# A change to a kernel

A Trainium2 kernel in raw Bass. Each change is traced through the code before it is run; then its result is given, and at the end why.

## The inputs

From the reference program:

~~~python
kernel_name = 'mk_decoder_preln_d1_seqx_r8_7b2801'
~~~

The reference program's inputs, by name, type and shape:

~~~text
x: float32 [128, 64, 128]
ctx_1024: float32 [128, 64, 128]
L0_attn_Wq: float32 [128, 128]
L0_attn_Wk: float32 [8, 128]
L0_attn_Wv: float32 [8, 128]
L0_xattn_Wi0: float32 [512, 256]
L0_xattn_Wh0: float32 [512, 128]
L0_xattn_bi0: float32 [512]
L0_xattn_bh0: float32 [512]
L0_xattn_Wi1: float32 [512, 128]
L0_xattn_Wh1: float32 [512, 128]
L0_xattn_bi1: float32 [512]
L0_xattn_bh1: float32 [512]
L0_xattn_Wq: float32 [128, 128]
L0_xattn_Wo: float32 [128, 256]
L0_xattn_bo: float32 [128]
L0_ffn_router_W: float32 [128, 8]
L0_ffn_router_b: float32 [8]
L0_ffn_W1: float32 [8, 128, 512]
L0_ffn_b1: float32 [8, 512]
L0_ffn_W2: float32 [8, 512, 128]
L0_ffn_b2: float32 [8, 128]
~~~

## The kernel

This version passes the check below. Parts that the changes do not touch are left out, as marked.

~~~python
from contextlib import ExitStack
import concourse.bass as bass
from concourse import mybir
F32 = mybir.dt.float32
F16 = mybir.dt.float16
BF16 = mybir.dt.bfloat16
I32 = mybir.dt.int32
U32 = mybir.dt.uint32
ALU = mybir.AluOpType
ACT = mybir.ActivationFunctionType
AX = mybir.AxisListType
P = 128
B, T, D = 128, 64, 128
# ... lines 14 to 26 left out
S = 4096.0
# ... lines 28 to 37 left out
def wait(eng, semaphore, value):
    if not (isinstance(value, int) and value <= 0):
        eng.wait_ge(semaphore, value)
def decoder_kernel(nc, x, ctxT, wqT, wkT, wvT, wi0T, wh0T, bi0, bh0, wi1T, wh1T, bi1, bh1,
# ... lines 42 to 44 left out
    with ExitStack() as persist:
# ... lines 46 to 55 left out
        ident = sbp("ident", [P, P])
# ... lines 57 to 98 left out
        with ExitStack() as c1:
# ... lines 100 to 144 left out
            with nc.Block() as block:
# ... lines 146 to 154 left out
                def _(act):
# ... lines 156 to 173 left out
                    for blk in range(20):
                        col = (S0 if blk < 12 else S1) + (8 if blk % 4 == 2 else 0)
                        nc.scalar.activation(WL[:, blk, 0, :], wl32[:, blk * P:(blk + 1) * P], ACT.Copy,
                                             scale=sc[:, col:col + 1]).then_inc(a_w, 1)
                    nc.scalar.activation(WO2[:, 0, :], wo_sb[:, 1, :], ACT.Copy,
                                         scale=sc[:, SV:SV + 1]).then_inc(a_w, 1)
                    for c in range(16):
                        act.wait_ge(p_k, c + 1)
                        nc.scalar.activation(KH[:, 0, c * 512:(c + 1) * 512], psA[:, c % 2, :], ACT.Copy,
                                             scale=sc[:, SK:SK + 1]).then_inc(a_k, 1)
                        act.wait_ge(p_v, c + 1)
                        nc.scalar.activation(VH[:, 0, 4 * c:4 * c + 4, :],
                                             psV[:, c % 2, :].rearrange("p (n d) -> p n d", d=D), ACT.Copy,
                                             scale=sc[:, SV:SV + 1]).then_inc(a_v, 1)
                @block.gpsimd
                def _(pool):
                    pool.memset(bb[:, :, :], 0.0).then_inc(s_bz, 1)
                    pool.memset(ident[:, :], 0.0).then_inc(s_const, 1)
# ... lines 192 to 196 left out
                    pool.affine_select(out=ident[:, :], in_=ident[:, :], compare_op=ALU.not_equal, fill=1.0,
# ... lines 198 to 212 left out
                    for layer in range(2):
                        bias_step(pool.tensor_scalar(bw[:, layer, :], bw[:, layer, :], sc[:, layer:layer + 1], S,
# ... lines 215 to 223 left out
                def _(pe):
                    pe.wait_ge(s_const, 8)
                    pe.wait_ge(v_mx, 8 + CCH)
                    nc.tensor.transpose(psS[0:8, 0:P], mx[:, :], ident[:, :]).then_inc(p_sc, 1)
# ... lines 228 to 245 left out
                def _(dve):
# ... lines 247 to 277 left out
                    nc.vector.tensor_scalar(dg[:, :], ident[0:8, 0:8], mxr[:, 0:1], None, ALU.mult).then_inc(v_sc, 1)
# ... lines 279 to 294 left out
                    step(nc.vector.tensor_scalar(sc[:, 4:6], tmp[:, 0:2], 0.5 / S, None, ALU.mult))
                    step(nc.vector.tensor_scalar(sc[:, 6:8], tmp[:, 2:4], 1.0 / S, None, ALU.mult))
# ... lines 297 to 300 left out
                    nc.vector.tensor_reduce(pm[:, :], ident[:, :].rearrange("p (h k) -> p h k", h=2), AX.X,
# ... lines 302 to 307 left out
                    nc.vector.tensor_reduce(par[:, 0:1], ident[0:64, 0:64:2], AX.X, ALU.add).then_inc(v_b, 1)
                    nc.vector.tensor_reduce(par[:, 1:2], ident[0:64, 1:64:2], AX.X, ALU.add).then_inc(v_b, 1)
                    dve.wait_ge(v_b, 3)
                    nc.vector.tensor_scalar(pmask[:, :, :], par[:, :].unsqueeze(2).broadcast_to([64, 2, 64]),
                                            S, None, ALU.mult).then_inc(v_b, 1)
# ... lines 313 to 326 left out
        with ExitStack() as c2:
# ... lines 328 to 340 left out
            xn = sb("xn", [P, 2, D])
            xh = sb("xh", [P, 2, 2, P], F16)
# ... lines 343 to 362 left out
            psK = ps("psK", [P, 512])
            psT = ps("psT", [P, 2, 512])
# ... lines 365 to 368 left out
            v_xn = sem("v_xn")
            p_xt = sem("p_xt")
            a_xh = sem("a_xh")
            v_xl = sem("v_xl")
# ... lines 373 to 375 left out
            v_qs = sem("v_qs")
            v_vb = sem("v_vb")
# ... lines 378 to 382 left out
            a_pt = sem("a_pt")
# ... lines 384 to 395 left out
            p_x1t = sem("p_x1t")
            v_x1h = sem("v_x1h")
            v_x1l = sem("v_x1l")
            s_x1 = sem("s_x1")
            g_wl = sem("g_wl")
            def has(n):
                return not isinstance(n, int) or 0 <= n < NPAIR
            def run_steps(eng, step):
                for i in range(-3, NPAIR + 7):
                    step(i, i % 2)
            with nc.Block() as block:
                @block.sync
                def _(sync):
                    x1w = x1_dram.rearrange("(n two) t d -> (two t) n d", two=2)
                    for n in range(0, NPAIR, 8):
                        sync.wait_ge(g_x1, n + 8)
                        sync.dma_start(x1w[:, n:n + 8, :], Xp[:, n:n + 8, :]).then_inc(s_x1, 16)
                    sync.wait_ge(s_x1, 16 * NPAIR // 8)
                @block.gpsimd
                def _(pool):
                    def weight_rest(blk):
                        col = (S0 if blk < 12 else S1) + (8 if blk % 4 == 2 else 0)
                        if blk > 0:
                            pool.wait_ge(g_wl, 2 * blk)
                        pool.tensor_scalar(wlt[:, :], wl32[:, blk * P:(blk + 1) * P], sc[:, col:col + 1], None,
                                           ALU.mult).then_inc(g_wl, 1)
                        pool.wait_ge(g_wl, 2 * blk + 1)
                        pool.tensor_tensor(WL[:, blk, 1, :], wlt[:, :], WL[:, blk, 0, :], ALU.subtract).then_inc(g_wl, 1)
                    pool.memset(mh4[:, :], -0.5).then_inc(g_mh, 1)
                    pool.wait_ge(g_mh, 1)
                    def x1_rstd(q):
                        k = 6 * q
                        pool.wait_ge(v_ag2, 4 * q + 4)
                        pool.tensor_scalar(ve4[:, :], x1_mv[:, 4 * q:4 * q + 4, 1], EPS, None, ALU.add).then_inc(g_r2, 1)
                        pool.wait_ge(g_r2, k + 1)
                        pool.tensor_tensor(yr4[:, :], ve4[:, :], mh4[:, :], ALU.pow).then_inc(g_r2, 1)
                        pool.wait_ge(g_r2, k + 2)
                        pool.tensor_scalar(ve4[:, :], ve4[:, :], -0.5, None, ALU.mult).then_inc(g_r2, 1)
                        pool.wait_ge(g_r2, k + 3)
                        pool.tensor_tensor(yu4[:, :], yr4[:, :], yr4[:, :], ALU.mult).then_inc(g_r2, 1)
                        pool.wait_ge(g_r2, k + 4)
                        pool.tensor_tensor(yu4[:, :], yu4[:, :], ve4[:, :], ALU.mult).then_inc(g_r2, 1)
                        pool.wait_ge(g_r2, k + 5)
                        pool.tensor_scalar(yu4[:, :], yu4[:, :], 1.5, None, ALU.add).then_inc(g_r2, 1)
                        pool.wait_ge(g_r2, k + 6)
                        pool.tensor_tensor(x1_rs[:, 4 * q:4 * q + 4], yr4[:, :], yu4[:, :], ALU.mult).then_inc(g_rs2, 1)
                    def step(i, u):
                        if 2 <= i < 12:
                            weight_rest(2 * i - 4)
                            weight_rest(2 * i - 3)
                        if has(i - 6):
                            n = i - 6
                            pool.wait_ge(g_rs2, n // 4 + 1)
                            wait(pool, p_x1t, n - 1)
                            pool.tensor_scalar(x1n[:, n % 2, :], Xp[:, n, :], x1_mv[:, n, 0:1], x1_rs[:, n:n + 1],
                                               ALU.subtract, ALU.mult).then_inc(g_x1n, 1)
                        if has(i - 1):
                            n = i - 1
                            pool.wait_ge(v_y, n + 1)
                            xrow = X[:, bass.ds(n * D, D)].rearrange("p (a g d) -> p a g d", a=QA, g=4)
                            nc.gpsimd.tensor_tensor(xrow, xrow, yv[:, 1 - u, :, :].rearrange("p (g a) d -> p a g d", g=4),
                                                    ALU.add).then_inc(g_x1, 1)
                        if has(i - 2) and i % 4 == 1:
                            x1_rstd((i - 2) // 4)
                    run_steps(pool, step)
                @block.tensor
                def _(pe):
                    pe.wait_ge(v_c, 7)
                    pe.wait_ge(v_w2, QA + 2)
                    def split3(out, w, x, first=0):
                        for k, (a, b) in enumerate(((0, 0), (1, 0), (0, 1))):
                            mm = nc.tensor.matmul(out, w(a), x(b), start=(k == 0), stop=(k == 2))
                        return mm
                    def scores(n, u):
                        for a in range(QA):
                            for b in range(2):
                                for g in range(4):
                                    mm = nc.tensor.matmul(
                                        psSc[64 * b:64 * b + 64, g, 64 * a:64 * a + 64],
                                        QS[32 * g:32 * g + 32, u, a * P + 64 * b:a * P + 64 * b + 64],
                                        KS[32 * g:32 * g + 32, u, 64 * b:64 * b + 64],
# ... lines 477 to 488 stand in the diff
                            wait(pe, v_sub, n)
                            scores(n, 1 - u).then_inc(p_s, 1)
                        if has(i - 1):
                            n = i - 1
                            pe.wait_ge(a_o, n + 1)
                            wait(pe, v_y, n)
                            if has(i) and not has(i + 1):
                                pe.wait_ge(v_sub, i + 1)
                            for k in range(2):
                                c0 = 256 + k * P
                                mm = nc.tensor.transpose(psSc[:, 0, c0:c0 + P], pv[:, k * P:(k + 1) * P], ident[:, :])
                            mm.then_inc(p_ot, 1)
                        if has(i):
                            pe.wait_ge(a_ex, i + 1)
# ... lines 503 to 508 stand in the diff
                                if hp % 4 == 3:
                                    mm.then_inc(p_pt, 1)
                        if has(i + 2):
# ... lines 512 to 517 stand in the diff
                        if has(i + 1):
                            wait(pe, v_vb, i + 1)
                            for b in range(2):
                                for h in range(2):
                                    mm = split3(psK[64 * h:64 * h + 64, 2 * P + DK * b:2 * P + DK * (b + 1)],
                                                lambda k: xh[:, 1 - u, k, 64 * b:64 * b + 64], lambda k: wvs[:, k, :])
                            mm.then_inc(p_v, 1)
                        elif has(i + 2):
                            pe.sem_inc(p_v, 1)
                        if has(i):
                            pe.wait_ge(v_vb, i + 1)
                            for half in range(2):
                                pe.wait_ge(a_pt, 2 * i + half + 1)
                                for b in range(2):
                                    c0 = half * P + 64 * b
                                    for j in range(4):
                                        mm = nc.tensor.matmul(psT[32 * j:32 * j + 32, 0, c0:c0 + 64],
                                                              VB[:, u, b, :, :, :].rearrange("p s h d -> p (s h d)"),
# ... lines 536 to 541 stand in the diff
                            wait(pe, v_x1l, n)
                            nc.tensor.transpose(psT[:, 1, 0:P], x1n[:, n % 2, :], ident[:, :]).then_inc(p_x1t, 1)
                    run_steps(pe, step)
                @block.scalar
                def _(act):
                    act.wait_ge(v_s2, 6)
                    act.wait_ge(v_c, 7)
                    for a in range(QA + 1):
                        nc.scalar.activation(wst[:, 0, a, :], wrep[:, a, :, :, :].rearrange("p g r d -> p (g r d)"), ACT.Copy,
# ... lines 551 to 560 stand in the diff
                                act.wait_ge(p_pt, 2 * i + k + 1)
                                nc.scalar.activation(prT[:, 4 * k:4 * k + 4, :].rearrange("p n t -> p (n t)"),
                                                     psT[:, k, :], ACT.Copy).then_inc(a_pt, 1)
                        if has(i + 2):
                            n = i + 2
                            act.wait_ge(p_q, n + 1)
                            wait(act, v_qs, n)
                            nc.scalar.activation(hq[:, :], psQ[:, :], ACT.Copy, scale=lo[:, 0:1]).then_inc(a_hq, 1)
                            act.wait_ge(p_v, i + 3)
                            nc.scalar.activation(hk[:, :], psK[:, P:2 * P], ACT.Copy, scale=lo[:, 1:2]).then_inc(a_hq, 1)
                        if has(i):
# ... lines 572 to 577 stand in the diff
                            nc.scalar.activation(pn, pn, ACT.Exp, scale=s2[:, 3:4]).then_inc(a_ex, 1)
                    run_steps(act, step)
                @block.vector
                def _(dve):
                    nc.vector.tensor_copy(
                        wrep[:, 0:QA, :, :, :].rearrange("p a g r d -> p (a g) r d"),
                        wq_sb[:, :].rearrange("p (h d) -> p h d", d=DK).unsqueeze(2).broadcast_to([P, NH, 4, DK])).then_inc(v_c, 1)
                    nc.vector.tensor_copy(
                        wrep[:, QA, :, :, :].rearrange("p g r d -> p (g r) d"),
                        wk_sb[:, :].unsqueeze(1).broadcast_to([P, 16, DK])).then_inc(v_c, 1)
                    nc.vector.tensor_reduce(m4[:, :], ident[:, :].rearrange("p (g r d) -> p r g d", g=4, r=4),
                                            AX.XY, ALU.add).then_inc(v_c, 1)
                    for u in range(2):
                        for b in range(2):
                            nc.vector.tensor_copy(VB[:, u, b, 1, :, :],
                                                  pm[:, :].unsqueeze(2).broadcast_to([P, 2, DK])).then_inc(v_c, 1)
                    dve.wait_ge(v_c, 7)
                    nc.vector.tensor_scalar(s2[:, 5:8], pw[:, 5:8], 2.0 ** -13, None, ALU.mult).then_inc(v_s2, 1)
                    dve.wait_ge(v_s2, 1)
                    nc.vector.reciprocal(s2[:, 0:3], s2[:, 5:8]).then_inc(v_s2, 1)
                    nc.vector.scalar_tensor_tensor(s2[:, 3:4], pw[:, 5:6], 2.0 ** -14 * DK ** -0.5, pw[:, 6:7],
                                                   ALU.mult, ALU.mult).then_inc(v_s2, 1)
                    nc.vector.tensor_scalar(s2[:, 4:5], pw[:, 7:8], 2.0 ** -13 / S, None, ALU.mult).then_inc(v_s2, 1)
                    dve.wait_ge(v_s2, 4)
                    nc.vector.tensor_scalar(pmv[:, :], pm[:, :], s2[:, 4:5], None, ALU.mult).then_inc(v_s2, 1)
                    nc.vector.tensor_tensor(lo[:, 0:1], m4[:, 2:3], m4[:, 3:4], ALU.add).then_inc(v_c, 1)
                    nc.vector.tensor_tensor(lo[:, 1:2], m4[:, 1:2], m4[:, 3:4], ALU.add).then_inc(v_c, 1)
                    dve.wait_ge(v_c, 9)
                    nc.vector.tensor_scalar(lo[:, :], lo[:, :], DOWN, None, ALU.mult).then_inc(v_s2, 1)
                    for a in range(QA + 1):
                        dve.wait_ge(a_w2, a + 1)
                        nc.vector.scalar_tensor_tensor(wst[:, 1, a, :], wrep[:, a, :, :, :].rearrange("p g r d -> p (g r d)"),
                                                       s2[:, a // QA:a // QA + 1], wst[:, 0, a, :],
                                                       ALU.mult, ALU.subtract).then_inc(v_w2, 1)
                    dve.wait_ge(a_w2, QA + 2)
                    nc.vector.scalar_tensor_tensor(wvs[:, 1, :], wv_sb[:, :], s2[:, 2:3], wvs[:, 0, :],
                                                   ALU.mult, ALU.subtract).then_inc(v_w2, 1)
                    dve.wait_ge(v_s2, 6)
                    mvf = mv[:, :, :].rearrange("p n k -> p (n k)")
                    def step(i, u):
                        if has(i - 2):
                            dve.wait_ge(g_x1, i - 1)
                            nc.vector.bn_stats(x1_stf[:, bass.ds((i - 2) * 6, 6)],
                                               X[:, bass.ds((i - 2) * D, D)]).then_inc(v_x1st, 1)
                        if has(i + 3):
                            n = i + 3
                            wait(dve, p_xt, n - 1)
                            nc.vector.tensor_scalar(xn[:, 1 - u, :], X[:, bass.ds(n * D, D)], mvf[:, bass.ds(n * 2, 1)],
                                                    rs[:, bass.ds(n, 1)], ALU.subtract, ALU.mult).then_inc(v_xn, 1)
# ... lines 627 to 638 stand in the diff
                            dve.wait_ge(v_x1h, n + 1)
                            nc.vector.scalar_tensor_tensor(XT[:, 1, 2 * n:2 * n + 2, :],
                                                           psT[:, 1, 0:P].rearrange("p (b t) -> p b t", t=T), S,
                                                           XT[:, 0, 2 * n:2 * n + 2, :], ALU.mult, ALU.subtract).then_inc(v_x1l, 1)
                        if has(i + 1):
                            n = i + 1
                            dve.wait_ge(p_s, n + 1)
                            if has(i - 1):
                                dve.wait_ge(p_ot, i)
                            sv = psSc[:, :, 0:256].rearrange("p g (a k) -> p g a k", a=QA)
                            mxv = pmx[:, 1 - u, :].rearrange("p (g a) -> p g a", g=4)
                            nc.vector.tensor_reduce(mxv, sv, AX.X, ALU.max).then_inc(v_m, 1)
                        if has(i - 1):
                            n = i - 1
                            dve.wait_ge(p_ot, n + 1)
                            po = psSc[:, 0, 256:512].rearrange("p (k s h d) -> p k s h d", s=2, h=2, d=DK)
                            rd = rden[:, :].rearrange("p (k h) -> p k h", h=2)
                            nc.vector.reciprocal(rd, po[:, :, 1, :, 0]).then_inc(v_rd, 1)
                            dve.wait_ge(v_rd, n + 1)
                            wait(dve, g_x1, n - 1)
                            nc.vector.tensor_tensor(
                                yv[:, 1 - u, :, :].rearrange("p (k h) d -> p k h d", h=2), po[:, :, 0, :, :],
                                rd.unsqueeze(3).broadcast_to([P, 8, 2, DK]), ALU.mult).then_inc(v_y, 1)
                        if has(i + 1):
                            n = i + 1
                            dve.wait_ge(v_m, n + 1)
                            wait(dve, p_pt, 2 * (n - 1))
                            nc.vector.tensor_tensor(pr[:, 1 - u, :, :].rearrange("p (g a) k -> p g a k", g=4), sv,
                                                    mxv.unsqueeze(3).broadcast_to([P, 4, QA, 64]),
                                                    ALU.subtract).then_inc(v_sub, 1)
                        if has(i - 2):
                            n = i - 2
                            dve.wait_ge(v_x1st, n + 1)
                            nc.vector.bn_aggr(x1_mv[:, n, :], x1_st[:, n, :]).then_inc(v_ag2, 1)
                        if has(i + 2):
                            n = i + 2
                            dve.wait_ge(a_hq, 2 * n + 1)
                            nc.vector.scalar_tensor_tensor(QS[:, u, :], psQ[:, :], DOWN, hq[:, :],
                                                           ALU.mult, ALU.subtract)
                            dve.wait_ge(a_hq, 2 * n + 2)
                            nc.vector.scalar_tensor_tensor(KS[:, u, :], psK[:, P:2 * P], DOWN, hk[:, :],
                                                           ALU.mult, ALU.subtract).then_inc(v_qs, 1)
                        if has(i + 1):
                            n = i + 1
                            dve.wait_ge(p_v, n + 2)
                            wait(dve, p_o, n - 1)
                            nc.vector.tensor_tensor(
                                VB[:, 1 - u, :, 0, :, :],
                                psK[:, 256:272].rearrange("p (b d) -> p b d", b=2).unsqueeze(2).broadcast_to([P, 2, 2, DK]),
                                pmv[:, :].unsqueeze(1).unsqueeze(3).broadcast_to([P, 2, 2, DK]),
                                ALU.mult).then_inc(v_vb, 1)
                    run_steps(dve, step)
        early_ctx.close()
        clear_semaphores()
        with ExitStack() as c4:
            def sb(name, shape, dt=F32):
                return c4.enter_context(nc.sbuf_tensor(name, shape, dt))
            class Group:
                pass
            G = []
            A32 = sb("a32", [P, 2 * GB])
            psS = c4.enter_context(nc.psum_tensor("sc_ab", [P, 512], F32))
            psM = c4.enter_context(nc.psum_tensor("mx_ab", [P, 512], F32))
            for g in range(2):
                q = Group()
                q.g = g
                t = "ab"[g]
                q.xs = sb(f"xs_{t}", [P, 2, GB], F16)
                q.gt = [sb(f"gt{l}_{t}", [P, 4, GB]) for l in range(2)]
                q.u = [sb(f"u{l}_{t}", [P, 2, GB]) for l in range(2)]
                q.c = [sb(f"c{l}_{t}", [P, GB]) for l in range(2)]
                q.tc = [sb(f"tc{l}_{t}", [P, GB]) for l in range(2)]
                q.os = [sb(f"os{l}_{t}", [P, GB]) for l in range(2)]
                q.h32 = [sb(f"h32{l}_{t}", [P, GB]) for l in range(2)]
                q.h = [sb(f"h{l}_{t}", [P, GB + PAD, 2], F16) for l in range(2)]
                q.a = sb(f"a_{t}", [P, GB, 2], F16)
                q.a32 = A32[:, g * GB:(g + 1) * GB]
                q.sm = sb(f"sm_{t}", [P, GB, 2])
                q.nm = sb(f"nm_{t}", [64, 1])
                q.p = sb(f"p_{t}", [64, 64])
# ... lines 719 to 723 left out
                ps = lambda n: c4.enter_context(nc.psum_tensor(f"{n}_{t}", [P, 512], F32))
                q.z = [ps("z0"), ps("z1")]
                q.S = psS
                q.M = psM
                q.Sv = q.S[:, :].rearrange("p (n w) -> p n w", w=WIDE)[:, :, 0:4]
# ... lines 729 to 813 left out
            v_xn = sem("v_xn4")
# ... lines 815 to 852 left out
            with nc.Block() as block:
# ... lines 854 to 881 left out
                def _(pe):
# ... lines 883 to 907 left out
                    def turn_a(n):
# ... lines 909 to 911 left out
                        nc.tensor.transpose(psE[:, 0:P], A32[:, :], ident[:, :]).then_inc(p_e1, 1)
                    def turn_xn(n):
                        pe.wait_ge(v_xn, n + 1)
                        pe.wait_ge(v_x2, n + 2) if live(n + 1) else None
                        nc.tensor.transpose(psE[:, 0:P], XN[:, :], ident[:, :]).then_inc(p_e2, 1)
# ... lines 917 to 933 left out
                    def half(L, A, lt, at, t, m, odd=-1):
                        odd = A.g if A else odd
                        last = isinstance(at, int) and at == T - 1
                        def scores(n0, n1):
                            for n in range(n0, n1):
                                pair = A.g * GP + n
                                for k in range(2):
                                    mm = nc.tensor.matmul(A.S[:, WIDE * n:WIDE * n + streamed(n)],
# ... lines 942 to 950 left out
                        if A:
# ... lines 952 to 955 left out
                            for k in range(2):
                                mm = nc.tensor.matmul(A.S[0:64, 0:64], A.sm[:, :, k], II[:, :],
# ... lines 958 to 968 left out
                        if A:
                            pe.wait_ge(A.s_pe, at + 1)
                            nc.tensor.transpose(A.S[:, 128:256], A.pe[:, :], ident[:, :]).then_inc(A.s_pt, 1)
# ... lines 972 to 1004 left out
                def _(act):
                    def half(L, A, lt, at, t, m, odd=-1):
                        odd = A.g if A else odd
                        def gate_tanh(l):
                            act.wait_ge(L.s_z[l], lt + 1)
                            nc.scalar.activation(L.gt[l][:, :, :].rearrange("p g b -> p (g b)"), L.z[l][:, 0:4 * GB],
                                                 ACT.Tanh, scale=sc[:, I0 + l:I0 + l + 1]).then_inc(L.s_tg[l], 1)
                        def out_gate(l):
                            act.wait_ge(L.s_tg[l], lt + 1)
                            nc.scalar.activation(L.os[l][:, :], L.gt[l][:, 3, :], ACT.Copy, scale=S / 2,
                                                 bias=S / 2).then_inc(L.s_os[l], 1)
                        def cell_tanh(l):
                            act.wait_ge(L.s_c[l], lt + 1)
                            nc.scalar.activation(L.tc[l][:, :], L.c[l][:, :], ACT.Tanh, scale=0.5).then_inc(L.s_tc[l], 1)
# ... lines 1019 to 1022 left out
                        if A:
                            act.wait_ge(A.s_nm, at + 1)
                            nc.scalar.activation(A.p[:, :], A.S[0:64, 0:64], ACT.Exp, bias=A.nm[:, 0:1],
# ... lines 1026 to 1030 left out
                        if odd == 1 and live(t - 2):
                            act.wait_ge(p_e2, t - 1)
                            wait(act, p_lr, t - 2)
                            nc.scalar.activation(xT[:, :], psE[:, 0:P], ACT.Copy).then_inc(a_xt, 1)
                        if odd == 1 and live(t - 3):
                            act.wait_ge(v_nm, t - 2)
                            wait(act, v_gate, t - 3)
                            nc.scalar.activation(eg[:, :], lr[:, 0, :], ACT.Exp, bias=nm[:, 0:1],
                                                 scale=-1.0, accum_out=sm[:, 0:1]).then_inc(a_eg, 1)
                        if odd == 0 and (live(t - 3) or live(t - 4)):
# ... lines 1041 to 1046 left out
                            nc.scalar.activation(lr[:, k0:k1, :], psF[:, NE * k0:NE * k1].rearrange("p (k e) -> p k e", e=NE),
                                                 ACT.Copy, scale=-1.0).then_inc(a_lr, 1)
                        if A:
                            act.wait_ge(A.s_ar, at + 1)
                            wait(act, p_e1, at)
                            nc.scalar.activation(A.a32[:, :], A.ar[:, :], ACT.Tanh, bias=bo_sb[:, 0:1],
                                                 scale=sc[:, IV:IV + 1]).then_inc(A.s_ta, 1)
# ... lines 1054 to 1059 left out
                def _(pool):
# ... lines 1061 to 1092 left out
                    def rstd(n):
                        ready(v_ag, n + 1)
                        ready(v_xn, n)
# ... lines 1096 to 1123 left out
                    def copy_xn(n, u):
                        ready(v_xn, n + 1)
# ... lines 1126 to 1146 left out
                def _(dve):
# ... lines 1148 to 1159 left out
                    for k in range(3):
                        bias_step(nc.vector.tensor_copy(rbh[:, :], rb_sb[:, :]))
                        if k == 0:
                            bias_step(nc.vector.tensor_scalar(rbw[:, :], rbh[:, :], ident[:, 0:1], None, ALU.mult))
                        else:
                            bias_step(nc.vector.scalar_tensor_tensor(rbw[:, :], rbh[:, :], ident[:, 32 * k:32 * k + 1], rbw[:, :],
# ... lines 1166 to 1179 left out
                    def normalise(n, u):
# ... lines 1181 to 1183 left out
                        nc.vector.tensor_scalar(XN[:, :], TOK[:, u, AT_X2:AT_GATE], mv[:, 0:1], rs[:, 0:1],
                                                ALU.subtract, ALU.mult).then_inc(v_xn, 1)
# ... lines 1186 to 1211 left out
                    def half(L, A, lt, at, t, m, odd=-1):
# ... lines 1213 to 1250 left out
                        if A:
                            dve.wait_ge(A.s_st, at + 1)
                            nc.vector.tensor_reduce(A.nm[:, :], A.S[0:64, 0:64], AX.X, ALU.max,
# ... lines 1254 to 1271 left out
                        if A:
                            dve.wait_ge(A.s_pt, at + 1)
                            nc.vector.tensor_copy(A.pm[:, 0:GB, 0], A.S[:, 128:192]).then_inc(A.s_pm, 1)
                            dve.wait_ge(A.s_pm, 2 * at + 1)
                            nc.vector.tensor_tensor(A.pm[:, 0:GB, 1], A.S[:, 128:192], A.pm[:, 0:GB, 0],
# ... lines 1277 to 1288 left out
                        if A:
                            dve.wait_ge(A.s_ta, at + 1)
                            nc.vector.tensor_scalar(A.a[:, :, 0], A.a32[:, :], S, None, ALU.mult).then_inc(A.s_ah, 1)
                            dve.wait_ge(A.s_ah, 2 * at + 1)
                            nc.vector.scalar_tensor_tensor(A.a[:, :, 1], A.a32[:, :], S, A.a[:, :, 0],
# ... lines 1294 to 1326 left out
        with ExitStack() as c5:
# ... lines 1328 to 1344 left out
            p_xt = sem("p_xt5")
# ... lines 1346 to 1364 left out
            with nc.Block() as block:
# ... lines 1366 to 1393 left out
                def _(pe):
                    def turn(j, u):
                        pe.wait_ge(d_x[u], 2 * (j - u) + 16)
                        wait(pe, a_xt, j - 1)
                        nc.tensor.transpose(psX[:, u % 2, 0:P], xr[:, u, 0:D], ident[:, :]).then_inc(p_xt, 1)
# ... lines 1399 to 1430 left out
                def _(act):
                    def turned(j, u):
                        act.wait_ge(p_xt, j + 1)
                        wait(act, p_hv, j - 1)
                        nc.scalar.activation(xgT[:, u, :], psX[:, u, 0:P], ACT.Copy).then_inc(a_xt, 1)
# ... lines 1436 to 1527 left out
~~~

## The check

Each version is built for the chip and then run in the instruction-level simulator with its race detector on. The run must end, and the outputs must be finite and agree with the reference within bounds. A version can fail by a data race, a semaphore race, a deadlock, NaN or inf, wrong values, a read of memory that it has not written, or a refusal by the build. The simulator fills memory that was never written with NaN and refuses most reads of bytes that still belong to an earlier tile. The race detector takes semaphore waits and drains, with what follows from them, as order. Queue order serves between TensorE's matmuls and transposes, except in the row-tile case below; on another engine it does not order a compute instruction's write after an earlier compute instruction's read, whatever the distance. It also counts as data races, when nothing orders them, two engines on one PSUM bank and 32-partition quadrant, reads included; two matmuls from different row tiles of one tiling mode into one bank and quadrant; and two Pool instructions in which different Q7 cores both read or both write the same 16 partitions, the cores being counted from each operand's start partition. A wait on an engine's compute instruction covers its earlier compute instructions. Most reads of SBUF or PSUM bytes last written under another tensor's name are refused, padding included.

## Change 1, to the kernel above

~~~diff
--- before.py
+++ after.py
@@ -477,12 +477,6 @@
                                         start=True, stop=True)
                         return mm
                     def step(i, u):
-                        if has(i + 2):
-                            n = i + 2
-                            pe.wait_ge(v_xn, n + 1)
-                            wait(pe, v_qs, n)
-                            wait(pe, v_vb, n - 1)
-                            nc.tensor.transpose(psK[:, 0:P], xn[:, u, :], ident[:, :]).then_inc(p_xt, 1)
                         if has(i + 1):
                             n = i + 1
                             pe.wait_ge(v_qs, n + 1)
@@ -503,6 +497,8 @@
                             for hp in range(8):
                                 if hp == 4 and has(i - 7):
                                     pe.wait_ge(v_x1l, i - 6)
+                                if hp == 4 and has(i + 2):
+                                    pe.wait_ge(v_xl, i + 3)
                                 mm = nc.tensor.transpose(psT[:, hp // 4, (hp % 4) * P:(hp % 4 + 1) * P],
                                                          pr[:, u, 2 * hp:2 * hp + 2, :].rearrange("p h k -> p (h k)"),
                                                          ident[:, :])
@@ -512,6 +508,8 @@
                             n = i + 2
                             pe.wait_ge(a_xh, n + 1)
                             pe.wait_ge(v_xl, n + 1)
+                            wait(pe, v_qs, n)
+                            wait(pe, v_vb, n - 1)
                             for a in range(QA):
                                 split3(psQ[:, a * P:(a + 1) * P], lambda k: wst[:, k, a, :], lambda k: xh[:, u, k, :])
                             split3(psK[:, P:2 * P], lambda k: wst[:, k, QA, :], lambda k: xh[:, u, k, :]).then_inc(p_q, 1)
@@ -536,6 +534,13 @@
                                                               prT[:, 4 * half + j, 64 * b:64 * b + 64],
                                                               start=True, stop=True)
                             mm.then_inc(p_o, 1)
+                        if has(i + 3):
+                            n = i + 3
+                            pe.wait_ge(v_xn, n + 1)
+                            wait(pe, v_xl, n)
+                            wait(pe, v_x1l, i - 6)
+                            wait(pe, a_pt, 2 * i + 2)
+                            nc.tensor.transpose(psT[:, 1, P:2 * P], xn[:, 1 - u, :], ident[:, :]).then_inc(p_xt, 1)
                         if has(i - 6):
                             n = i - 6
                             pe.wait_ge(g_x1n, n + 1)
@@ -551,10 +556,6 @@
                                              scale=s2[:, a // QA:a // QA + 1]).then_inc(a_w2, 1)
                     nc.scalar.activation(wvs[:, 0, :], wv_sb[:, :], ACT.Copy, scale=s2[:, 2:3]).then_inc(a_w2, 1)
                     def step(i, u):
-                        if has(i + 2):
-                            n = i + 2
-                            act.wait_ge(p_xt, n + 1)
-                            nc.scalar.activation(xh[:, u, 0, :], psK[:, 0:P], ACT.Copy, scale=S).then_inc(a_xh, 1)
                         if has(i):
                             wait(act, p_o, i)
                             for k in range(2):
@@ -572,6 +573,12 @@
                             act.wait_ge(p_o, i + 1)
                             wait(act, p_ot, i)
                             nc.scalar.activation(pv[:, :], psT[:, 0, 0:2 * P], ACT.Copy).then_inc(a_o, 1)
+                        if has(i + 3):
+                            n = i + 3
+                            act.wait_ge(p_xt, n + 1)
+                            if has(i - 6):
+                                act.wait_ge(p_x1t, i - 5)
+                            nc.scalar.activation(xh[:, 1 - u, 0, :], psT[:, 1, P:2 * P], ACT.Copy, scale=S).then_inc(a_xh, 1)
                         if has(i + 1):
                             act.wait_ge(v_sub, i + 2)
                             pn = pr[:, 1 - u, :, :].rearrange("p h k -> p (h k)")
@@ -627,12 +634,14 @@
                         if has(i - 7):
                             n = i - 7
                             dve.wait_ge(p_x1t, n + 1)
+                            if has(i + 2):
+                                dve.wait_ge(a_xh, i + 3)
                             nc.vector.tensor_scalar(XT[:, 0, 2 * n:2 * n + 2, :], psT[:, 1, 0:P].rearrange("p (b t) -> p b t", t=T),
                                                     S, None, ALU.mult).then_inc(v_x1h, 1)
                         if has(i + 2):
                             n = i + 2
                             dve.wait_ge(a_xh, n + 1)
-                            nc.vector.scalar_tensor_tensor(xh[:, u, 1, :], psK[:, 0:P], S, xh[:, u, 0, :],
+                            nc.vector.scalar_tensor_tensor(xh[:, u, 1, :], psT[:, 1, P:2 * P], S, xh[:, u, 0, :],
                                                            ALU.mult, ALU.subtract).then_inc(v_xl, 1)
                         if has(i - 7):
                             n = i - 7
~~~

### Trace

1. The hunks, in order.
- H1, PE: removes the transpose `xn[:, u]` to `psK[:, 0:P]` (n=i+2) with its waits `v_xn`, `v_qs`, `v_vb` and its `p_xt` increment.
- H2, PE: adds `v_xl >= i+3` before hp=4 of the pr transposes (psT bank 1).
- H3, PE: adds `v_qs >= n` and `v_vb >= n-1` before the psQ/psK matmuls.
- H4, PE: new transpose `xn[:, 1-u]` to `psT[:, 1, P:2P]` (n=i+3), waiting on `v_xn`, `v_xl`, `v_x1l`, `a_pt`, incrementing `p_xt`.
- H5, ACT: removes the copy `psK[:, 0:P]` to `xh[:, u, 0]`.
- H6, ACT: new copy `psT[:, 1, P:2P]` to `xh[:, 1-u, 0]`, waiting on `p_xt` and `p_x1t`, incrementing `a_xh`.
- H7, DVE: adds `a_xh >= i+3` before the XT read; the xh low part now reads `psT[:, 1, P:2P]`.

2. Shapes and slots. `psT` is [P, 2, 512] fp32, so index 1 is one 2 KiB bank; the fp32 transpose writes columns 128..255, legal for PE. `xrow` has QA·4·d = 128 and `sv` has 256 columns as a=QA by 64, so QA=4. B=128 in pairs gives NPAIR=64, and steps run -3..70. With n=i+3, n%2 = 1-u. DVE writes `xn[:, 1-u]` at step i, PE reads `xn[:, 1-u]` at step i. ACT writes `xh` slot n%2; DVE and PE at step n-2 use slot u = n%2. At i=-3: u=1, slot 0, n=0. At i=-2: u=0 reads slot 0. The slots agree, and columns 128..255 are written under `psT` before ACT reads them.

3. Counts. `p_xt`, `a_xh`, `v_xl`, `v_xn` each rise once per n, 0..63. `a_pt` rises twice per i in 0..63. H4 runs for i ≤ 60 and waits for at most `a_pt` 122. For i<0 the value 2i+2 ≤ 0 is skipped. `v_x1l >= i-6` is met by DVE step i (n=i-7). Each semaphore keeps one producer, so no wait can be met by a different increment.

4. Bank 1 users. PE step i writes hp 4..7, then XT(i+3) from H4, then X1T(i-6) into columns 0..127. The Trainium skill, PSUM — Partial Sum Buffer, states that two engines on one bank and quadrant collide even at disjoint columns and even when both read. So every pair needs an order.

5. Is XT(i+3) ordered after earlier readers? ACT's `prT` copy k=1 of step i: `a_pt >= 2i+2`. DVE's low part of n=i+2 at step i: `v_xl >= i+3`. DVE's second XT read of step i: `v_x1l >= i-6`, which covers the first. ACT's copy of n=i+2: DVE waited `a_xh >= i+3` before that `v_xl` increment. All four are covered, and X1T behind it inherits the waits. For i=61..69 H4 is absent. X1T(i-6) then needs ACT's `prT` read of step i ≤ 63, and the PV matmuls ahead of it wait `a_pt >= 2i+half+1`. `wait(pe, v_x1l, n)` remains for DVE.

6. Does ACT's H6 read overlap X1T? At i=10: ACT waits `p_xt >= 14` and `p_x1t >= 5`, the count after X1T(4). The read follows both writes. For i<6 no X1T exists. The next PE write to bank 1 is hp=4 of step i+1, which waits `v_xl >= i+4`; DVE raised that after `a_xh >= i+4`. At i=60: hp=4 of step 61 has has(63) true and waits `v_xl >= 64`. At i=-3 and -2 the next writer is H4 itself, with `v_xl >= n`. Ordered throughout.

7. ACT against DVE on bank 1. DVE step i reads columns 0..127 after `p_x1t` and now `a_xh >= i+3`, which is ACT's H6 read of step i-1. The low part waits the same value. ACT's next bank 1 read is `prT` k=1 of step i, behind `p_pt >= 2i+2`. PE raised that after hp=4, which waited `v_x1l >= i-6` and `v_xl >= i+3`. For steps -3..-1, without has(i), ACT's next read is H6, behind `p_xt`, whose transpose waited `v_xl`. For i ≥ 62 the last H6 read (step 60) was already awaited at DVE step 61. No pair is left open.

8. Waits lost with H1: psK and psQ. The Q/K matmuls of step i (n=i+2) now carry `v_qs >= i+2` (DVE step i-1 reads of psQ and psK, after `a_hq`, so ACT's reads too) and `v_vb >= i+1` (the VB read of psK at step i-1). The V matmuls wait `v_vb >= i+1` as before. The scores block keeps `v_qs >= i+2`, which also protects the V write at i=62 where has(i+2) is false. ACT's `hk` read still waits `p_v >= i+3`. psK loses one writer and two readers.

9. Is `xn` reused safely? DVE's write for n waits `p_xt >= n-1`, the transpose of n-2 from the same slot. That holds unchanged.

10. Is `xh` overwritten too early? ACT writes slot 1-u, part 0, at step i. Earlier readers of that slot: Q/K matmuls of step i-1, V matmuls of step i (`xh[:, 1-u]`, n=i+1), and DVE's low part at step i-1. XT(i+3) is issued after the V matmuls of step i, and the Trainium skill, TensorE: Matmul & The Clock Gate, says matmuls complete in program order; `p_xt >= i+4` therefore covers them. DVE's read is covered by the `v_xl >= i+3` wait before that transpose. DVE's write of part 1 at step i+1 follows `a_xh >= i+4` and inherits the same order.

11. Could the new waits form a cycle? PE step i, H4, needs `v_xn(i+3)`, `v_xl(i+2)` and `v_x1l(i-7)`, all early in DVE step i. Those need `g_x1 >= i-1` (Pool step i-1, fed by DVE step i-1 `v_y`), `p_xt >= i+2` (PE step i-2), `p_x1t >= i-6` (PE step i-1) and `a_xh >= i+3` (ACT step i-1). ACT step i-1 needs PE's XT and X1T of step i-1. X1T(i-7) needs `g_x1n` from Pool step i-1, which comes before the `v_y` wait and depends on older steps.

12. The Exp now sits behind H6 in ACT's step. PE step i+1 waits `a_ex >= i+2`, raised at the end of ACT step i after PE finishes step i. PE step i needs from ACT: `a_o` and `a_ex` of step i-1, `a_xh >= i+3` of step i-1, and `a_pt` from the head of step i. It needs from DVE `v_qs >= i+2` and `v_vb >= i+1`, both step i-1, and `v_sub >= i+1`, also step i-1. DVE's tail in step i needs `a_hq`, issued before H6. Every edge points to an earlier place. Opening trips: DVE xn(0), PE XT(0), ACT xh(0), DVE step -2 low part, PE Q/K(0).

13. Row tiles and written bits. The 32-row score matmuls go to psSc; XT is a full-array transpose, and it rewrites all columns that its readers use. The pr data in columns 128..255 has been copied out by then, and XT data is consumed before hp=5 overwrites it.

14. No race, cycle or unwritten read was found, and the values computed are those of the earlier version. The riskiest new access is ACT's read of `psT[:, 1, P:2P]` between X1T and the next pr transposes, closed by `act.wait_ge(p_x1t, i - 5)` and `pe.wait_ge(v_xl, i + 3)`. The version is expected to pass.

Verdict before the run: it passes the check (chance of passing: 88 in 100).

### Result

The version passed the check. It also gave the right result on a Trainium2 chip.

## Why change 1 passed

A near version failed with a data race:

~~~text
PsumBankConflict: PSUM bank conflict (core 0): DVE READ(psT) and the earlier Activation READ(psT) both use PSUM bank 7, partitions 0-31, and nothing orders them: the earlier instruction is Activation instruction #138 and engine DVE is only synchronized with Activation instructions through #136.
Prior Instruction I-8369 : ACT Activation wait:S[p_x1t]>=1 out=[dt.float16@xh_set+256:[[512, 128], [1, 128]]] in=[dt.float32@psT_set+640:[[1024, 128], [1, 128]], 0, 4096, 0] func=ActivationFunctionType.Copy  update:S[a_xh]++1
[cut]
~~~

From that version to this one:

~~~diff
--- before.py
+++ after.py
@@ -635,4 +635,6 @@
                             n = i - 7
                             dve.wait_ge(p_x1t, n + 1)
+                            if has(i + 2):
+                                dve.wait_ge(a_xh, i + 3)
                             nc.vector.tensor_scalar(XT[:, 0, 2 * n:2 * n + 2, :], psT[:, 1, 0:P].rearrange("p (b t) -> p b t", t=T),
                                                     S, None, ALU.mult).then_inc(v_x1h, 1)
~~~

The change puts a second occupant, the transposed `xn`, into columns `P:2 * P` of `psT[:, 1]`, the bank whose columns `0:P` DVE reads for `XT`. The deciding rule, from the check and from the Trainium skill, PSUM — Partial Sum Buffer, is that two engines on one bank and quadrant collide even when both read, and at disjoint columns.

The near version shows the weak place. ACT's new copy at step i waits `p_x1t >= i - 5`. DVE's `XT` read at step i+1 waits `p_x1t >= n + 1` with n = i-6, the same value, so one transpose releases both readers. The message names the first case: an ACT Copy with `wait:S[p_x1t]>=1`, input `psT_set+640` (512 + 128, the new columns), updating `a_xh`. That is step 6, n = 9. The DVE reader is cut from the message, but the code fixes it: in the near version the `XT[:, 0, ...]` read of step 7 is the only DVE read of `psT` that comes after `p_x1t >= 1` and before DVE waits `a_xh >= 10`.

The line `dve.wait_ge(a_xh, i + 3)` closes it: at i = 7 it asks for 10, which that copy raises. The same wait before the low part of `xh` stands after this read and cannot cover it. For i ≥ 62 the last value, 64, was already awaited at step 61. The near version on a chip: not run; the skill page reports such a collision as a hardware error with wrong data.

The trace in hindsight. The forecast was right. Step 7 decided it: it paired ACT's moved read with DVE's read of columns 0..127 and closed the pair with `a_xh >= i+3`, the line the near version lacks. Step 14 ranked the PE neighbours of that read as the riskiest, while the near version broke on the DVE side.

Step 5 holds but leaves i=64..69 implicit: the PV matmuls ahead of X1T that wait `a_pt` stand under `has(i)` and exist only to i=63. For 64..69 the earlier wait `a_pt >= 128` carries over.

`NPAIR` = 64 and `QA` = 4 in step 2 were inferred from printed shapes, their definitions being left out. The pass settles that no cycle arises from steps 11 and 12.

To carry over. When a moved PSUM result comes to share a bank with data that another engine reads, order every pair of ACT and DVE readers of that bank against each other, not only against PE's writes. Two readers on different engines, in one PSUM bank and quadrant, that wait on the same producer count are released together and need a wait between them.
